# A change to a kernel

A Trainium2 kernel in raw Bass. Each change is traced through the code before it is run; then its result is given, and at the end why.

## The inputs

From the reference program:

~~~python
kernel_name = 'mk_metaformer_d2_conv_nhwc128_r2_1d9582'
~~~

The reference program's inputs, by name, type and shape:

~~~text
x: float32 [1, 128, 128, 64]
L0_conv_mask: float32 [1, 128, 128]
L0_conv_gamma: float32 [64]
L0_conv_beta: float32 [64]
L0_conv_Wq: float32 [64, 128]
L0_conv_Wk: float32 [64, 128]
L0_conv_Wv: float32 [64, 128]
L0_conv_Wb: float32 [64, 4]
L0_conv_Wu: float32 [64, 128]
L0_conv_bu: float32 [128]
L0_conv_Wo: float32 [128, 64]
L0_conv_bo: float32 [64]
L0_ffn_W: float32 [64, 64]
L0_ffn_V: float32 [64, 64]
L0_ffn_gamma: float32 [64]
L0_ffn_beta: float32 [64]
L1_conv_in_w: float32 [256, 64]
L1_conv_conv_w: float32 [128, 4]
L1_conv_conv_b: float32 [128]
L1_conv_x_w: float32 [36, 128]
L1_conv_dt_w: float32 [128, 4]
L1_conv_dt_b: float32 [128]
L1_conv_A_log: float32 [128, 16]
L1_conv_D: float32 [128]
L1_conv_out_w: float32 [64, 128]
L1_ffn_router_w: float32 [64, 8]
L1_ffn_router_b: float32 [8]
L1_ffn_expert_w: float32 [8, 64, 64]
L1_ffn_expert_b: float32 [8, 64]
~~~

## The kernel

This version passes the check below. Parts that the changes do not touch are left out, as marked.

~~~python
import numpy as np
from contextlib import ExitStack
import concourse.bass as bass
from concourse import mybir
F32 = mybir.dt.float32
BF16 = mybir.dt.bfloat16
I32 = mybir.dt.int32
ACT = mybir.ActivationFunctionType
ALU = mybir.AluOpType
AX = mybir.AxisListType
S = 128
Q = 128
# ... lines 13 to 15 left out
GT = GR * Q
# ... lines 17 to 21 left out
def need(eng, sem, count):
    if not (isinstance(count, int) and count <= 0):
        eng.wait_ge(sem, count)
# ... lines 25 to 68 left out
def norm_stage(nc, c, name, var_scale, var_add, evacuate, halves=1, twice=False, load=None, more_loads=None,
               more_sets=None, before=None, use=None, keep=None):
    CR, RING = 8, 4
# ... lines 72 to 75 left out
    GPC = 1 if paired else R // GR
    wide = 2 if twice else halves
    with ExitStack() as ctx:
# ... lines 79 to 152 left out
        def _(act):
            def step(i, k, j, has):
# ... lines 155 to 164 left out
                if has(3):
                    for b in range(GPC):
                        g = (k - 3) * GPC + b
                        act.wait_ge(turned, g + 1)
                        slot = ((j - 3) * GPC + b) % RING
                        at = ((j - 3) * GPC + b) // RING
                        turn = g // RING if i is None else GPC * i + at
                        evacuate(*((g, ps[:, slot, :], slot, turn) if keep is not None else
                                   (g, ps[:, slot, :]))).then_inc(taken, 1)
# ... lines 174 to 196 left out
        def _(pe):
            def step(i, k, j, has):
                if has(2):
                    slot = (j - 2) % RING
                    pe.wait_ge(scaled, k - 1)
                    for b in range(GPC):
                        need(pe, taken, (k - 2) * GPC + b - RING + 1)
                        bank = ps[:, ((j - 2) * GPC + b) % RING, :]
                        for r in range(GR):
                            block_in = out[:, slot, b * GR + r, :, :].rearrange("q a d -> q (a d)")
# ... lines 207 to 217 left out
            if before is not None:
                before()
            run(pe, step, use is not None)
def attention_stage(nc, c, A, x_in):
    with ExitStack() as ctx:
# ... lines 223 to 245 left out
        def set_constants(done):
            nc.gpsimd.memset(ones[:, :], 1.0).then_inc(done, 1)
# ... lines 248 to 269 left out
        with ExitStack() as bctx:
# ... lines 271 to 284 left out
            norm_stage(nc, c, "at_n", 1.0 + 1e-5, 1e-5 * 1e-6, evacuate, load=x_in, more_loads=load_weights,
                       more_sets=set_constants, before=wake, use=pair)
# ... lines 287 to 290 left out
            copied, masked, turned, mask_turned, done = (sem(n) for n in ("copied", "masked", "turned", "mask_turned", "done"))
# ... lines 292 to 306 left out
            def _(dve):
                dve.wait_ge(mask_turned, 1)
                nc.vector.tensor_copy(maskT[:, :], pst[:, 0:128]).then_inc(done, 1)
                nc.vector.tensor_copy(bo_all[:, :], pst[:, 128:128 + D]).then_inc(done, 1)
                nc.vector.tensor_scalar(mask[:, :], mask[:, :], 1.0, NEG, ALU.subtract, ALU.mult).then_inc(masked, 1)
                nc.vector.tensor_scalar(wo[:, :], wo[:, :], 0.5, None, ALU.mult).then_inc(done, 1)
                dve.wait_ge(masked, 1)
                dve.wait_ge(turned, 1)
                for h in range(HEADS):
                    nc.vector.tensor_tensor(bias[:, h, :], psb[:, h, :], mask[:, :], ALU.add).then_inc(done, 1)
                dve.wait_ge(done, 3 + HEADS)
# ... lines 318 to 331 left out
def attention_rows(nc, c, xT, xg, wq, wk, wvu, wo, bo_all, maskT, bias):
    with ExitStack() as ctx:
        def sb(name, shape, dt=F32):
            return ctx.enter_context(nc.sbuf_tensor(name, shape, dt))
        qT, kT, gate = sb("ar_qT", [128, 2, GT]), sb("ar_kT", [128, 2, GT]), sb("ar_gate", [128, 2, GT])
# ... lines 337 to 440 left out
        def _(dve):
# ... lines 442 to 452 left out
            def apply_gate(r, j, g, k):
# ... lines 454 to 456 left out
                nc.vector.scalar_tensor_tensor(out=og[:, j % 2, :], in0=gate[:, k, tile(j)], scalar=1.0, in1=o_T,
# ... lines 458 to 505 left out
        def _(act):
# ... lines 507 to 514 left out
            def take_u(g, k):
                act.wait_ge(u_made, g + 1)
                need(act, gated, GR * (g - 1))
                nc.scalar.activation(gate[:, k, :], ps_p[:, :], ACT.Tanh, scale=0.5).then_inc(u_taken, 1)
# ... lines 519 to 530 left out
            def step(r, j, g, k, has, pair):
                if has(1):
                    exponentiate(r - 1, (j - 1) % GR)
                if j == 0 and has(0) and not (isinstance(g, int) and g == 0):
# ... lines 535 to 545 left out
def recurrence_stage(nc, c, W, V, gamma, beta, later_loads):
# ... lines 547 to 549 left out
    assert CH * L == T
    with ExitStack() as ctx:
# ... lines 552 to 574 left out
        def clear_corners(done):
            for m in (wd, vd):
                nc.gpsimd.memset(m[0:D, D:2 * D], 0.0).then_inc(done, 1)
                nc.gpsimd.memset(m[D:2 * D, 0:D], 0.0).then_inc(done, 1)
# ... lines 579 to 654 left out
        with ExitStack() as sctx:
# ... lines 656 to 669 left out
            def drive(pe, slot, j, first=False):
                return nc.tensor.matmul(pu[:, slot, 0:HALF], lhsT=wT[:, :], rhs=at(n, j), start=True, stop=first)
# ... lines 672 to 674 left out
            def at(tile, j):
                return tile[:, j, :] if isinstance(j, int) else tile[:, bass.ds(j, 1), :].rearrange("p a c -> p (a c)")
            @block.tensor
            def _(pe):
                def step(t, slot, before, summed, stepped):
                    if t is not None:
                        pe.wait_ge(stepped, t)
                    nc.tensor.matmul(pu[:, slot, 0:HALF], lhsT=vT[:, :], rhs=before, start=False,
                                     stop=True).then_inc(summed, 1)
                def drive_strand(t, v, first=False):
                    return nc.tensor.matmul(strand_bank(t, v), lhsT=wT[:, :], rhs=n[:, t % L, strand[v]], start=True,
                                            stop=first)
                def add_strand(t, v, before):
                    nc.tensor.matmul(strand_bank(t, v), lhsT=vT[:, :], rhs=before, start=False,
                                     stop=True).then_inc(summed[v], 1)
                for v in range(2):
                    drive_strand(0, v, first=True).then_inc(summed[v], 1)
# ... lines 692 to 730 left out
            def _(act):
                nc.scalar.preload_act_table_set("sigmoid_and_others")
                def step(t, slot, out, summed, stepped):
                    act.wait_ge(summed, t + 1)
                    nc.scalar.activation(out, pu[:, slot, 0:HALF], ACT.Sigmoid, bias=cc[:, :]).then_inc(stepped, 1)
# ... lines 736 to 772 left out
        with ExitStack() as octx:
            DEEP = 4
            ring = octx.enter_context(nc.sbuf_tensor("rn_ring", [128, DEEP, GR, Q], F32))
# ... lines 776 to 788 left out
                    group(k, k)
                with act.Fori(1, groups // DEEP) as i:
                    for k in range(DEEP):
                        group(DEEP * i + k, k)
            @block.tensor
            def _(pe):
                def group(g, k):
                    pe.wait_ge(copied, g + 1)
                    need(pe, added, 2 * (g - DEEP + 1))
                    for j in range(GR):
                        ins = nc.tensor.transpose(ps[:, k, j, :, :].rearrange("p a d -> p (a d)"),
                                                  ring[:, k, j, :], c.ident[:, :])
                    ins.then_inc(turned, 1)
                for k in range(DEEP):
                    group(k, k)
                with pe.Fori(1, groups // DEEP) as i:
                    for k in range(DEEP):
                        group(DEEP * i + k, k)
            @block.vector
            def _(dve):
                with dve.Fori(0, groups // DEEP) as i:
                    for k in range(DEEP):
                        g = DEEP * i + k
                        dve.wait_ge(turned, g + 1)
                        for half in range(2):
                            rows = c.x[:, bass.ds(g * GR + half * (S // 2), GR), :]
                            nc.vector.tensor_tensor(rows, rows, ps[:, k, :, half, :], ALU.add).then_inc(added, 1)
                dve.wait_ge(added, 2 * groups)
INNER, STATES, RANK, TAPS = 128, 16, 4, 4
TC = 1024
HALF = TC // 2
RING = 4
# ... lines 821 to 828 stand in the diff
FLAT = STATES * TC // 128
BLOCKS = TC // Q
class ScanWeights:
    def __init__(self, nc, ctx, W):
        def sb(name, shape):
            return ctx.enter_context(nc.sbuf_tensor(name, shape, F32))
        self.nc, self.W = nc, W
        self.inx, self.inz = sb("sw_inx", [INNER, D]), sb("sw_inz", [INNER, D])
        self.cw, self.xw = sb("sw_cw", [INNER, TAPS]), sb("sw_xw", [RANK + BCW, INNER])
        self.dtw, self.al, self.ow = sb("sw_dtw", [RANK, INNER]), sb("sw_al", [INNER, STATES]), sb("sw_ow", [D, INNER])
        self.cb, self.db, self.dd = sb("ss_cb", [INNER, 1]), sb("ss_db", [INNER, 1]), sb("ss_D", [INNER, 1])
    def load(self, sp, loaded):
        W, n = self.W, 0
        with self.nc.allow_non_contiguous_dma(reason="512 weights"):
            for dst, src in ((self.inx[:, :], W["in_w"][0:INNER, :]), (self.inz[:, :], W["in_w"][INNER:2 * INNER, :]),
                             (self.cw[:, :], W["conv_w"]), (self.cb[:, :], col_of(W["conv_b"])),
                             (self.xw[:, :], W["x_w"]), (self.dtw[:, :], W["dt_w"].rearrange("d r -> r d")),
                             (self.db[:, :], col_of(W["dt_b"])), (self.al[:, :], W["A_log"]),
                             (self.dd[:, :], col_of(W["D"])), (self.ow[:, :], W["out_w"])):
                sp.dma_start(dst, src).then_inc(loaded, 16)
                n += 16
        return n
def state_space_stage(nc, c, w, y_scratch, rows, nd, split):
    with ExitStack() as ctx:
        def sb(name, shape, dt=F32):
            return ctx.enter_context(nc.sbuf_tensor(name, shape, dt))
        k = dict(
            taps=sb("ss_taps", [128, 2, 2, INNER]),
            z=sb("ss_wz", [D, INNER]), bc=sb("ss_wbc", [INNER, BCW]), dt=sb("ss_wdt", [INNER, INNER]),
            out=sb("ss_wout", [INNER, D]), cb=w.cb, db=w.db, dd=w.dd, dg=sb("ss_dg", [INNER, INNER]), A=sb("ss_A", [INNER, STATES]),
            sel=sb("ss_sel", [128, STATES], BF16))
        zero = sb("ss_zero", [D, PAD + 1])
# ... lines 861 to 910 left out
                                            tp[:, way, pair, :, :].rearrange("p a d -> p (a d)"), c.ident[:, :])
                nc.tensor.transpose(ps[0:D, 1, 0:128], inz[:, :], c.ident[:, :])
                nc.tensor.transpose(ps[:, 1, 128:128 + D], ow[:, :], c.ident[0:D, 0:D])
                nc.tensor.transpose(ps[:, 1, 256:256 + RANK + BCW], xw[:, :], c.ident[0:RANK + BCW, 0:RANK + BCW])
                nc.tensor.matmul(ps[:, 2, 0:128], lhsT=xw[0:RANK, :], rhs=dtw[:, :], start=True,
                                 stop=True).then_inc(turned, 1)
        with ExitStack() as nctx:
            SLOTS = 4
            turned_n = nctx.enter_context(nc.sbuf_tensor("ss_turned", [128, SLOTS, GT], F32))
            kept = [c.sem("ss_kept%d" % j) for j in range(SLOTS)]
            edged = c.sem("ss_edged")
            def evacuate(g, ps, slot, turn):
                need(nc.scalar, kept[slot], turn if isinstance(turn, int) and turn <= 0 else 32 * turn)
                return nc.scalar.copy(turned_n[:, slot, :], ps)
            def keep(sp, taken):
                with nc.allow_non_contiguous_dma(reason="the zeros beside the first and the last token"):
                    for at in (0, T + PAD + 1):
                        sp.dma_start(nd[:, at:at + PAD + 1 - (at > 0)], zero[:, 0:PAD + 1 - (at > 0)]).then_inc(edged, 16)
                for g in range(NG // 2):
                    sp.wait_ge(taken, g + 1)
                    both = nd[:, PAD + 1 + 2 * g * GT:PAD + 1 + 2 * (g + 1) * GT].rearrange("d (p a q) -> d p a q", a=2, q=Q)
                    for a in range(2):
                        sp.dma_start(both[:, :, a, :], turned_n[a * D:(a + 1) * D, g % SLOTS, :].rearrange(
                            "d (p q) -> d p q", q=Q)).then_inc(kept[g % SLOTS], 16)
                sp.wait_ge(edged, 32)
                for j in range(SLOTS):
                    sp.wait_ge(kept[j], 16 * (NG // SLOTS))
            norm_stage(nc, c, "ss_n", 1.0, 1e-6, evacuate, keep=keep)
        state_scan(nc, c, nd, k, y_scratch, rows, split)
class Way:
    def __init__(self, back, by_v, by_a, before):
        self.back, self.v, self.a, self.before = back, by_v, by_a, before
# ... lines 943 to 955 stand in the diff
        if r >= size:
            return n * STATES + units(self)[r - size] + 1
        w = self.before if isinstance(n, int) and n == self.start else self
        if w is None:
            return 0
        last = [units(w)[q] for q in range(len(units(w))) if q % ring(w) == r]
        return (n - 1) * STATES + last[-1] + 1 if last else 0
def state_scan(nc, c, nd, k, y_scratch, rows, split):
    U = STATES
    forward = Way(False, BY_VECTOR[0], BY_SCALAR[0], None)
# ... lines 966 to 972 stand in the diff
        def sem(name):
            return c.sem("s_" + name)
        ns = sb("n", [128, 2, TC + 2 * PAD])
        xc, dt, dtx = sb("xc", [128, 2, TC]), sb("dt", [128, 2, TC]), sb("dtx", [128, 2, TC])
        bcs = sb("bcs", [128, 2, TC], BF16)
        brow = sb("brow", [BCW, TC])
        flat, rest = sb("flat", [128, FLAT]), sb("rest", [128, FLAT])
        parts = sb("parts", [128, 3, FLAT], BF16)
        h, hc = sb("h", [128, RING, TC]), sb("hc", [128, RING, TC])
        cc = sb("cc", [128, C_RING, TC])
        dA = sb("dA", [128, 5, TC])
        bb, dbx = sb("bb", [128, B_RING, TC]), sb("dbx", [128, B_RING, TC])
        ta, tb, tc = (sb(s, [128, TC]) for s in ("ta", "tb", "tc"))
        state, zero = sb("state", [128, STATES]), sb("zero", [128, 1])
        yo = sb("yo", [128, TC])
        bT, dtxT = sb("bT", [128, 2, BLOCKS, STATES]), sb("dtxT", [128, BLOCKS, INNER])
        sT = sb("sT", [128, TURN_RING, BLOCKS, INNER])
        zs = sb("zs", [128, 2, TC])
        yf = sb("yf", [128, TC])
        bank = lambda name: ctx.enter_context(nc.psum_tensor("s_" + name, [128, TC], F32))
        p_u = [bank("pu0"), bank("pu1")]
        p_y, p_p = bank("py"), bank("pp")
        b_made, v_injected, g_injected, v_decayed, g_decayed, scanned, kept, read, summed, half_summed = (
            sem(s) for s in ("b_made", "v_inj", "g_inj", "v_dec", "g_dec", "scanned", "kept", "read", "summed",
                             "half_summed"))
        (conv, conv_taken, z_made, z_copied, z_taken, dt_made, relu_made, abs_made, e_made, u_made, log_made, lost_made,
         sum_made, dt_summed, dt_done, dtx_done, bc_made, y_taken, y_joined, y_gated, projected,
         x_done, y_stored, y_loaded, zeroed) = (
            sem(s) for s in ("conv", "conv_t", "z", "z_c", "z_t", "dt", "relu", "abs", "e", "u", "log", "lost",
                             "sum", "dt_s", "dt_d", "dtx", "bc", "y_t", "y_j", "y_g",
                             "proj", "x_d", "y_st", "y_ld", "zero"))
        r_copied, r_stored, f_loaded, high, remained, middle, lowest, p_stored = (
            sem(s) for s in ("r_copied", "r_stored", "f_loaded", "high", "remained", "middle", "lowest", "p_stored"))
        bt_made, bt_taken, x_turned, xt_taken, scaled, turned_in = (
            sem(s) for s in ("bt_made", "bt_taken", "x_turned", "xt_taken", "scaled", "turned_in"))
# ... lines 1008 to 1010 left out
        b_spread = [sem("b_spread%d" % j) for j in range(B_RING)]
        block = ctx.enter_context(nc.Block())
        halves = [slice(0, HALF), slice(HALF, TC)]
        def after(w, n, par, s, nxt):
            return (w, n, par, s) if s < U else (nxt, n + 1, 1 - par, s - U)
        def base(m):
            return (ALL - 1 - m) * TC if m >= NC else m * TC
        def run(eng, unit, prepare=lambda w: (), tail=lambda w: (), own=lambda w: ()):
            def chunk(w, n, par, first=False, last=False):
                before = w.before if first else w
                nxt = w if not last else backward if w is forward else None
                for s in range(U):
                    unit(w, n, par, s, before, nxt)
                    if nxt is not None:
                        for at, step in prepare(nxt):
                            if at == s:
                                step(nxt, n + 1, 1 - par)
                    if before is not None:
                        for at, step in tail(before):
                            if at == s:
                                step(before, n - 1, 1 - par)
                    for at, step in own(w):
                        if at == s:
                            step(w, n, par)
            for _, step in prepare(forward):
                step(forward, 0, 0)
            for w in (forward, backward):
                chunk(w, w.start, 0, first=True)
                chunk(w, w.start + 1, 1)
                with eng.Fori(1, NC // 2 - 1) as i:
                    chunk(w, 2 * i + w.start, 0)
                    chunk(w, 2 * i + (w.start + 1), 1)
                chunk(w, w.start + NC - 2, 0)
# ... lines 1044 to 1057 stand in the diff
                        ins.then_inc(z_made, 1)
                return step
# ... lines 1060 to 1069 stand in the diff
                        at = PAD + off + hf.start
                        ins = nc.tensor.matmul(p_p[:, hf], lhsT=k["taps"][:, int(w.back), pair, :],
                                               rhs=ns[:, par, at:at + HALF], start=(pair == 0), stop=(pair == 1))
                    if hf.start:
                        ins.then_inc(conv, 1)
# ... lines 1075 to 1083 stand in the diff
                return step
            def in_out(hf):
                def step(w, m, par):
                    pe.wait_ge(conv_taken, m + 1)
                    ins = nc.tensor.matmul(p_p[0:BCW, hf], lhsT=k["bc"][:, :], rhs=xc[:, par, hf], start=True, stop=True)
                    if hf.start:
                        ins.then_inc(bc_made, 1)
# ... lines 1091 to 1096 stand in the diff
                ins.then_inc(bt_made, 1)
            def turn_x(w, m, par):
                pe.wait_ge(dtx_done, m + 1)
                for j in range(BLOCKS):
                    ins = nc.tensor.transpose(p_p[:, j * Q:(j + 1) * Q], dtx[:, par, j * Q:(j + 1) * Q], c.ident[:, :])
                ins.then_inc(x_turned, 1)
            def turn_in(w, n, par, s):
                r = w.a.index(s)
                pe.wait_ge(scaled, w.upto(A, n) + r + 1)
                need(pe, scanned, n * U + s - 1)
                for j in range(BLOCKS):
                    ins = nc.tensor.transpose(p_u[s % 2][:, j * Q:(j + 1) * Q], sT[:, r % TURN_RING, j, :], c.ident[:, :])
                ins.then_inc(turned_in, 1)
            def spread_b(w, n, par, s):
                if s == w.v[0]:
                    pe.wait_ge(p_loaded[par], 8 * (n + 2 - par))
                need(pe, scanned, n * U + s - 1)
                for hf in halves:
                    ins = nc.tensor.matmul(p_u[s % 2][:, hf],
                                           lhsT=k["sel"][:, s:s + 1].to_broadcast([128, 128]),
                                           rhs=bcs[:, par, hf], start=True, stop=True)
                ins.then_inc(b_made, 1)
            def total(w, n, par, s):
                if s == 0 and w.of(n) is forward:
                    need(pe, y_taken, 2 * n)
                elif s == 0:
                    need(pe, y_gated, n - NC)
                pe.wait_ge(read, n * U + s + 1)
                for hf in halves:
                    ins = nc.tensor.matmul(p_y[:, hf], lhsT=c.ident[:, :], rhs=hc[:, s % RING, hf],
                                           start=(s == 0), stop=(s == U - 1))
                    if s == U - 1 and not hf.start:
                        ins.then_inc(half_summed, 1)
                ins.then_inc(summed, 1)
            def add_input(hf):
                def step(w, n, par):
                    nc.tensor.matmul(p_y[:, hf], lhsT=k["dg"][:, :], rhs=xc[:, par, hf], start=False, stop=False)
                return step
            def add_forward(hf):
                def step(w, n, par):
                    pe.wait_ge(y_loaded, 16 * (n - NC + 1))
                    ins = nc.tensor.matmul(p_y[:, hf], lhsT=c.ident[:, :], rhs=yf[:, hf], start=False, stop=False)
                    if hf.start:
                        ins.then_inc(y_joined, 1)
                return step
# ... lines 1142 to 1148 stand in the diff
                    ins = nc.tensor.matmul(p_p[:, j * D:(j + 1) * D], lhsT=yo[:, j * Q:(j + 1) * Q],
                                           rhs=k["out"][:, :], start=True, stop=True)
                ins.then_inc(projected, 1)
            def unit(w, n, par, s, before, nxt):
                if before is None and s == 0 and s in w.v:
                    spread_b(w, 0, 0, 0)
                mw, m, mpar, ms = after(w, n, par, s + 1, nxt)
                if mw is not None and ms in mw.v:
                    spread_b(mw, m, mpar, ms)
                if mw is not None and ms in mw.a:
                    turn_in(mw, m, mpar, ms)
                if s >= LAG_SUM:
                    total(w, n, par, s - LAG_SUM)
                elif before is not None:
                    total(before, n - 1, 1 - par, s - LAG_SUM + U)
            a, b = halves
# ... lines 1165 to 1172 stand in the diff
            run(pe, unit, prepare.get, tail.get, own.get)
            for s in range(U - LAG_SUM, U):
                total(backward, ALL - 1, 1, s)
            project(backward, ALL - 1, 1)
        @block.scalar
        def _(act):
            def take_z(w, n, par):
                act.wait_ge(z_made, n - NC + 1)
                need(act, y_gated, n - NC - 1)
                nc.scalar.copy(zs[:, par, :], p_p[:, :]).then_inc(z_copied, 1)
            def silu_x(w, m, par):
                act.wait_ge(conv, m + 1)
                need(act, summed, U * (m - 2) + 1)
                need(act, dtx_done, m - 1)
                nc.scalar.activation(xc[:, par, :], p_p[:, :], ACT.Silu, bias=k["cb"][:, :]).then_inc(conv_taken, 1)
                if isinstance(m, int) and m == 0:
                    exp_log_tables()
            def silu_z(w, m, par):
                act.wait_ge(z_copied, m - NC + 1)
                nc.scalar.activation(zs[:, par, :], zs[:, par, :], ACT.Silu).then_inc(z_taken, 1)
            def exp_log_tables(*_):
                nc.scalar.preload_act_table_set("natural_log_exp_and_others")
            def softplus_relu(w, m, par):
                act.wait_ge(dt_made, m + 1)
                need(act, dt_summed, m)
                nc.scalar.activation(tc[:, :], p_p[:, :], ACT.Relu, bias=k["db"][:, :]).then_inc(relu_made, 1)
            def softplus_abs(w, m, par):
                need(act, lost_made, m)
                nc.scalar.activation(ta[:, :], p_p[:, :], ACT.Abs, bias=k["db"][:, :]).then_inc(abs_made, 1)
            def softplus_exp(w, m, par):
                act.wait_ge(abs_made, m + 1)
                act.wait_ge(relu_made, m + 1)
# ... lines 1205 to 1212 left out
            def take_dt(w, m, par):
                act.wait_ge(dt_summed, m + 1)
                need(act, v_decayed, w.upto(DEC, m - 1))
                need(act, g_decayed, w.upto(G, m - 1))
                nc.scalar.copy(dt[:, par, :], p_p[:, :]).then_inc(dt_done, 1)
            def bc_rows(w, m, par):
                act.wait_ge(bc_made, m + 1)
                need(act, r_stored, 16 * m)
                nc.scalar.copy(brow[:, :], p_p[0:BCW, :]).then_inc(r_copied, 1)
                act.wait_ge(r_copied, m + 1)
                nc.scalar.dma_start(rows[int(w.back)][bass.ds(m - w.start, 1), :, :].rearrange("a r t -> (a r) t"), brow[:, :]).then_inc(r_stored, 16)
            def take_columns_b(w, m, par):
                act.wait_ge(bt_made, m + 1)
                nc.scalar.copy(bT[:, par, :, :].rearrange("p j s -> p (j s)"), p_p[:, 0:BLOCKS * STATES]).then_inc(bt_taken, 1)
            def take_turned_x(w, m, par):
                act.wait_ge(x_turned, m + 1)
                need(act, scaled, w.upto(A, m))
                nc.scalar.copy(dtxT[:, :, :].rearrange("p j d -> p (j d)"), p_p[:, :]).then_inc(xt_taken, 1)
            def scale(w, n, par, s):
                r = w.a.index(s)
                if r == 0:
                    act.wait_ge(bt_taken, n + 1)
                    act.wait_ge(xt_taken, n + 1)
                need(act, turned_in, w.upto(A, n) + r + 1 - TURN_RING)
# ... lines 1237 to 1247 left out
            def decay_v(w, n, par, s):
                if s == w.d[0]:
                    act.wait_ge(dt_done, n + 1)
                need(act, scanned, w.past(DEC, n, s, lambda v: v.decay_ring))
                nc.scalar.activation(dA[:, w.d.index(s) % w.decay_ring, :], dt[:, par, :], ACT.Exp,
                                     scale=k["A"][:, s:s + 1]).then_inc(v_decayed, 1)
            def decay_g(n, par, s):
                need(act, scanned, n * U + s - 1)
                nc.scalar.activation(p_u[s % 2][:, :], dt[:, par, :], ACT.Exp,
                                     scale=k["A"][:, s:s + 1]).then_inc(g_decayed, 1)
            def keep(w, n, s):
                act.wait_ge(scanned, n * U + s + 1)
                e = 0 if w.back else TC - 1
                nc.scalar.copy(state[:, s:s + 1], h[:, s % RING, e:e + 1]).then_inc(kept, 1)
            def take_y(w, m, par):
                need(act, y_stored, 16 * m)
                act.wait_ge(half_summed, m + 1)
                nc.scalar.copy(yo[:, halves[0]], p_y[:, halves[0]]).then_inc(y_taken, 1)
                act.wait_ge(summed, U * (m + 1))
                nc.scalar.copy(yo[:, halves[1]], p_y[:, halves[1]]).then_inc(y_taken, 1)
            def unit(w, n, par, s, before, nxt):
                if before is None and s == 0:
                    for j in range(DECAY_AHEAD):
                        if j in w.d:
                            decay_v(w, 0, 0, j)
                mw, m, mpar, ms = after(w, n, par, s + 1, nxt)
                if mw is not None and ms in mw.g:
                    decay_g(m, mpar, ms)
                mw, m, mpar, ms = after(w, n, par, s + DECAY_AHEAD, nxt)
                if mw is not None and ms in mw.d:
                    decay_v(mw, m, mpar, ms)
                if s >= 2:
                    keep(w, n, s - 2)
                elif before is not None:
                    keep(before, n - 1, s - 2 + U)
                mw, m, mpar, ms = after(w, n, par, s + SCALE_AHEAD, nxt)
                if mw is not None and ms in mw.a:
                    scale(mw, m, mpar, ms)
            first = [(1, silu_x), (4, bc_rows)]
# ... lines 1287 to 1293 stand in the diff
            run(act, unit, prepare.get, tail.get, own.get)
            silu_z(backward, ALL - 1, 1)
        @block.gpsimd
        def _(pool):
            def linear_and_log(w, m, par):
                pool.wait_ge(relu_made, m + 1)
                pool.wait_ge(log_made, m + 1)
                nc.gpsimd.tensor_tensor(tc[:, :], tc[:, :], tb[:, :], ALU.add).then_inc(sum_made, 1)
            def part_rest(w, m, par):
                pool.wait_ge(high, m + 1)
                need(pool, lowest, m)
                need(pool, middle, m)
                nc.gpsimd.tensor_tensor(rest[:, :], flat[:, :], parts[:, 0, :], ALU.subtract).then_inc(remained, 1)
            def part_low(w, m, par):
                pool.wait_ge(middle, m + 1)
                pool.wait_ge(remained, m + 1)
                nc.gpsimd.tensor_tensor(parts[:, 2, :], rest[:, :], parts[:, 1, :], ALU.subtract).then_inc(lowest, 1)
            def inject(w, n, par, s):
# ... lines 1312 to 1318 stand in the diff
            def read_c(n, s):
                pool.wait_ge(c_spread[s % C_RING], 16 * (n * (U // C_RING) + s // C_RING + 1))
                pool.wait_ge(scanned, n * U + s + 1)
                need(pool, summed, n * U + s + 1 - RING)
                nc.gpsimd.tensor_tensor(hc[:, s % RING, :], h[:, s % RING, :], cc[:, s % C_RING, :],
                                        ALU.mult).then_inc(read, 1)
            def unit(w, n, par, s, before, nxt):
                mw, m, mpar, ms = after(w, n, par, s + INJECT_AHEAD, nxt)
                if mw is not None and ms in mw.g:
                    inject(mw, m, mpar, ms)
                if s:
                    read_c(n, s - 1)
                elif before is not None:
                    read_c(n - 1, U - 1)
            nc.gpsimd.memset(zero[:, :], 0.0).then_inc(zeroed, 1)
            nc.gpsimd.memset(bcs[:, :, :], 0.0).then_inc(zeroed, 1)
            prepare = [(8, part_rest), (9, linear_and_log), (10, part_low)]
            assert min(forward.g) >= INJECT_AHEAD
            run(pool, unit, lambda w: prepare)
            read_c(ALL - 1, U - 1)
        @block.vector
        def _(dve):
            def lost(w, m, par):
                dve.wait_ge(u_made, m + 1)
                dve.wait_ge(e_made, m + 1)
                nc.vector.scalar_tensor_tensor(out=p_p[:, :], in0=ta[:, :], scalar=1.0, in1=p_p[:, :],
                                               op0=ALU.subtract, op1=ALU.subtract).then_inc(lost_made, 1)
            def step_sum(w, m, par):
                dve.wait_ge(sum_made, m + 1)
                dve.wait_ge(lost_made, m + 1)
                nc.vector.tensor_tensor(p_p[:, :], tc[:, :], p_p[:, :], ALU.subtract).then_inc(dt_summed, 1)
            def dt_x(w, m, par):
                dve.wait_ge(dt_done, m + 1)
                need(dve, v_injected, w.upto(V, m - 1))
                need(dve, g_injected, w.upto(G, m - 1))
                nc.vector.tensor_tensor(dtx[:, par, :], p_p[:, :], xc[:, par, :], ALU.mult).then_inc(dtx_done, 1)
            def gate(w, m, par):
                need(dve, projected, m - NC)
                if isinstance(m, int) and m == NC:
                    dve.wait_ge(y_stored, 16 * NC)
                dve.wait_ge(z_taken, m - NC + 1)
                dve.wait_ge(summed, U * (m + 1))
                nc.vector.tensor_tensor(yo[:, :], p_y[:, :], zs[:, par, :], ALU.mult).then_inc(y_gated, 1)
            def add_x(w, m, par):
                dve.wait_ge(projected, m - NC + 1)
                rows = TC // Q
                xr = c.x[:, bass.ds(m * -rows + (ALL - 1) * rows, rows), :]
                nc.vector.tensor_tensor(xr, xr, p_p[:, 0:rows * D].rearrange("p (r d) -> p r d", d=D),
                                        ALU.add).then_inc(x_done, 1)
            def inject(w, n, par, s):
                if s == w.v[0]:
                    dve.wait_ge(dtx_done, n + 1)
                dve.wait_ge(b_made, w.upto(V, n) + w.v.index(s) + 1)
                nc.vector.tensor_tensor(p_u[s % 2][:, :], p_u[s % 2][:, :], dtx[:, par, :],
                                        ALU.mult).then_inc(v_injected, 1)
            def unit(w, n, par, s, before, nxt):
                if before is None and s == 0 and s in w.v:
                    inject(w, 0, 0, 0)
                u = n * U + s
                flow = lambda t: t[:, ::-1] if w.back else t[:, :]
                need(dve, kept, u + 1 - RING)
                need(dve, read, u + 1 - RING)
                if s in w.d:
                    r = w.d.index(s)
                    dve.wait_ge(v_decayed, w.upto(DEC, n) + r + 1)
                    if s in w.a:
                        dve.wait_ge(turned_in, w.upto(A, n) + w.a.index(s) + 1)
                    else:
                        dve.wait_ge(v_injected, w.upto(V, n) + w.v.index(s) + 1)
                    decays, inputs = dA[:, r % w.decay_ring, :], p_u[s % 2][:, :]
                else:
                    r = w.g.index(s)
                    dve.wait_ge(g_injected, w.upto(G, n) + r + 1)
                    dve.wait_ge(g_decayed, w.upto(G, n) + r + 1)
                    decays, inputs = p_u[s % 2][:, :], dbx[:, r % B_RING, :]
                begun = zero[:, 0:1] if isinstance(n, int) and n == w.start else state[:, s:s + 1]
                nc.vector.tensor_tensor_scan(out=flow(h[:, s % RING, :]), data0=flow(decays), data1=flow(inputs),
                                             initial=begun, op0=ALU.mult, op1=ALU.add).then_inc(scanned, 1)
                mw, m, mpar, ms = after(w, n, par, s + 1, nxt)
                if mw is not None and ms in mw.v:
# ... lines 1399 to 1405 stand in the diff
        @block.sync
        def _(sp):
            way_of = lambda m: backward if m >= NC else forward
            def load_n(m):
                if m >= 2:
                    sp.wait_ge(conv, m - 1)
                need(sp, z_made, m - NC - 1)
                W_ = TC + 2 * PAD
                for half in range(2):
                    sp.dma_start(ns[half * D:(half + 1) * D, m % 2, :],
                                 nd[:, base(m) + 1 - half:base(m) + 1 - half + W_]).then_inc(n_loaded[m % 2], 16)
            def spread_row(dst, m, row, spread):
                src = rows[m // NC][m % NC, row, :].rearrange("(a t) -> a t", a=1).to_broadcast([128, TC])
                sp.dma_start(dst, src).then_inc(spread, 16)
            def spread_c(n, s):
                if s == 0:
                    sp.wait_ge(r_stored, 16 * (n + 1))
                need(sp, read, n * U + s + 1 - C_RING)
                spread_row(cc[:, s % C_RING, :], n, STATES + s, c_spread[s % C_RING])
            def spread_b(n, s):
                w = way_of(n)
# ... lines 1427 to 1433 stand in the diff
                need(sp, remained, m)
                src = rows[m // NC][m % NC, 0:STATES, :].rearrange("r (b t) -> (r b) t", t=FLAT)
                sp.dma_start(flat[:, :], src).then_inc(f_loaded, 16)
            def store_parts(m):
                sp.wait_ge(lowest, m + 1)
                sp.dma_start(split[m // NC][m % NC, :, :, :].rearrange("k s (b t) -> (s b) k t", t=FLAT),
                             parts[:, :, :]).then_inc(p_stored, 16)
            def load_parts(m):
                sp.wait_ge(p_stored, 16 * (m + 1))
                need(sp, b_made, way_of(m).upto(V, m - 1))
                sp.dma_start(bcs[0:3 * STATES, m % 2, :],
                             split[m // NC][m % NC, :, :, :].rearrange("k s t -> (k s) t")).then_inc(p_loaded[m % 2], 16)
            def store_y(n):
                sp.wait_ge(y_taken, 2 * n + 2)
                sp.dma_start(y_scratch[:, base(n):base(n) + TC], yo[:, :]).then_inc(y_stored, 16)
            def load_y(n):
                if n == NC:
                    sp.wait_ge(y_stored, 16 * NC)
                need(sp, y_joined, n - NC)
                sp.dma_start(yf[:, :], y_scratch[:, base(n):base(n) + TC]).then_inc(y_loaded, 16)
            load_n(0)
            load_n(1)
            sp.wait_ge(zeroed, 2)
            load_flat(0)
            store_parts(0)
            load_parts(0)
            for s in range(4):
                if s in forward.g:
                    spread_b(0, s)
            for n in range(ALL):
                last = n == ALL - 1
                for s in range(U):
                    if s == 8 and 0 < n <= NC:
                        store_y(n - 1)
                    if n >= NC and s == (10 if n == NC else 3):
                        load_y(n)
                    m, ms = n + (s + 4) // U, (s + 4) % U
                    if m < ALL and ms in way_of(m).g:
                        spread_b(m, ms)
                    spread_c(n, s)
                    if s == 8 and not last:
                        load_flat(n + 1)
                    if s == 13 and not last:
                        store_parts(n + 1)
                    if s == 14 and not last:
                        load_parts(n + 1)
                    if s == 11 and n + 2 < ALL:
                        load_n(n + 2)
EXPERTS = 8
def experts_stage(nc, c, W, out):
    SLOTS = 4
    with ExitStack() as ctx:
# ... lines 1486 to 1496 left out
        def set_ones(done):
            nc.gpsimd.memset(we[D:128, :, :], 0.0).then_inc(done, 1)
# ... lines 1499 to 1532 left out
        norm_stage(nc, c, "ex_n", 1.0, 1e-5, evacuate, more_loads=load_weights, more_sets=set_ones, before=router_there,
# ... lines 1534 to 1721 left out
~~~

## The check

Each version is built for the chip and then run in the instruction-level simulator with its race detector on. The run must end, and the outputs must be finite and agree with the reference within bounds. A version can fail by a data race, a semaphore race, a deadlock, NaN or inf, wrong values, a read of memory that it has not written, or a refusal by the build. The simulator fills memory that was never written with NaN and refuses most reads of bytes that still belong to an earlier tile.

## Change 1, to the kernel above

~~~diff
--- before.py
+++ after.py
@@ -821,8 +821,8 @@
 C_RING, B_RING, TURN_RING = 4, 2, 2
 DECAY_AHEAD, INJECT_AHEAD, SCALE_AHEAD, LAG_SUM = 3, 2, 3, 4
 BY_VECTOR = ((0, 1, 4, 7, 8, 11, 13, 15),
-             (0, 1, 3, 4, 6, 8, 9, 11, 12, 14))
-BY_SCALAR = ((3, 5, 9, 12), ())
+             (0, 1, 3, 6, 7, 9, 12, 13, 15))
+BY_SCALAR = ((3, 5, 9, 12), (4, 10))
 NC = T // TC
 PAD = 4
 BCW = 2 * STATES
@@ -943,13 +943,18 @@
         self.start = before.start + NC if before is not None else 0
         self.d = tuple(sorted(by_v + by_a))
         self.g = tuple(s for s in range(STATES) if s not in self.d)
-        self.decay_ring = 4 if len(self.d) % 4 == 0 else 5
+        self.decay_ring = 5 if len(self.d) % 5 == 0 else 4
     def of(self, n):
         return self.before if isinstance(n, int) and self.before is not None and n <= self.start else self
     def upto(self, units, n, each=1):
         w = self.of(n)
         per = len(units(w)) // each
         done = NC * (len(units(w.before)) // each) if w.before is not None else 0
+        return n * per + (done - w.start * per)
+    def spreads(self, n, slot):
+        w = self.of(n)
+        per = len(range(slot, len(w.g), B_RING))
+        done = NC * len(range(slot, len(w.before.g), B_RING)) if w.before is not None else 0
         return n * per + (done - w.start * per)
     def past(self, units, n, s, ring):
         r, size = units(self).index(s), ring(self)
@@ -966,7 +971,6 @@
     backward = Way(True, BY_VECTOR[1], BY_SCALAR[1], forward)
     ALL = 2 * NC
     V, A, DEC, G = (lambda w: w.v), (lambda w: w.a), (lambda w: w.d), (lambda w: w.g)
-    assert forward.a and not backward.a
     with ExitStack() as ctx:
         def sb(name, shape, dt=F32):
             return ctx.enter_context(nc.sbuf_tensor("s_" + name, shape, dt))
@@ -1044,14 +1048,12 @@
                 chunk(w, w.start + NC - 1, 1, last=True)
         @block.tensor
         def _(pe):
-            def bc_taken(w, m):
-                pe.wait_ge(*((bt_taken, m + 1) if w is forward else (r_copied, m + 1)))
             def gate_in(hf):
                 def step(w, n, par):
                     last = isinstance(n, int) and n == ALL - 1
                     pe.wait_ge(r_copied, ALL if last else n + 2)
                     if last:
-                        pe.wait_ge(dtx_done, ALL)
+                        pe.wait_ge(xt_taken, ALL)
                     ins = nc.tensor.matmul(p_p[:, hf], lhsT=k["z"][:, :],
                                            rhs=ns[0:D, par, PAD + hf.start:PAD + hf.stop], start=True, stop=True)
                     if hf.start:
@@ -1060,10 +1062,7 @@
             def convolve(hf):
                 def step(w, m, par):
                     pe.wait_ge(n_loaded[par], 16 * (m + 2 - par))
-                    if w is forward or (isinstance(m, int) and m == NC):
-                        need(pe, xt_taken, m)
-                    else:
-                        pe.wait_ge(dtx_done, m)
+                    need(pe, xt_taken, m)
                     if w.back:
                         need(pe, x_done, m - NC - 2)
                     for pair, off in enumerate((1, 3) if w.back else (0, -2)):
@@ -1075,9 +1074,7 @@
                 return step
             def step_size(hf):
                 def step(w, m, par):
-                    bc_taken(w, m)
-                    if w.back:
-                        need(pe, z_copied, m - NC)
+                    pe.wait_ge(bt_taken, m + 1)
                     ins = nc.tensor.matmul(p_p[:, hf], lhsT=k["dt"][:, :], rhs=xc[:, par, hf], start=True, stop=True)
                     if hf.start:
                         ins.then_inc(dt_made, 1)
@@ -1091,6 +1088,8 @@
                 return step
             def columns_b(w, m, par):
                 pe.wait_ge(r_copied, m + 1)
+                if w.back:
+                    need(pe, z_copied, m - NC)
                 for j in range(BLOCKS):
                     ins = nc.tensor.matmul(p_p[:, j * STATES:(j + 1) * STATES], lhsT=xc[:, par, j * Q:(j + 1) * Q],
                                            rhs=k["bc"][:, 0:STATES], start=True, stop=True)
@@ -1142,7 +1141,7 @@
             def project(w, m, par):
                 end = lambda count, most: min(count, most) if isinstance(m, int) else count
                 pe.wait_ge(y_gated, m - NC + 1)
-                pe.wait_ge(dtx_done, end(m + 3, ALL))
+                pe.wait_ge(xt_taken, end(m + 3, ALL))
                 pe.wait_ge(z_copied, end(m - NC + 2, NC))
                 need(pe, x_done, m - NC)
                 for j in range(TC // Q):
@@ -1165,8 +1164,8 @@
             shared = [(0, convolve(a)), (1, convolve(b)), (2, in_out(a)), (3, in_out(b))]
             prepare = {
                 forward: shared + [(4, columns_b), (6, step_size(a)), (6, step_size(b)), (13, turn_x)],
-                backward: shared + [(5, step_size(a)), (6, step_size(b))]}
-            tail = {forward: (), backward: [(13, project)]}
+                backward: shared + [(5, columns_b), (6, step_size(a)), (6, step_size(b)), (13, turn_x)]}
+            tail = {forward: (), backward: [(14, project)]}
             add = [(8, add_input(a)), (9, add_input(b))]
             own = {forward: add,
                    backward: [(4, gate_in(a)), (4, gate_in(b))] + add + [(10, add_forward(a)), (11, add_forward(b))]}
@@ -1287,7 +1286,7 @@
             rest_of = [(7, part_high), (7, softplus_relu), (7, softplus_abs), (8, softplus_exp), (8, softplus_one),
                        (8, softplus_log), (9, part_middle), (11, take_dt)]
             prepare = {forward: first + [(5, take_columns_b)] + rest_of + [(14, take_turned_x)],
-                       backward: first + rest_of}
+                       backward: first + [(6, take_columns_b)] + rest_of + [(14, take_turned_x)]}
             tail = {forward: [(LAG_SUM - 1, take_y)], backward: [(1, silu_z)]}
             tables = [(1, exp_log_tables)]
             own = {forward: tables, backward: tables + [(5, take_z)]}
@@ -1312,7 +1311,7 @@
                 r = w.g.index(s)
                 if r == 0:
                     pool.wait_ge(dtx_done, n + 1)
-                pool.wait_ge(b_spread[r % B_RING], 16 * (w.upto(G, n, B_RING) + r // B_RING + 1))
+                pool.wait_ge(b_spread[r % B_RING], 16 * (w.spreads(n, r % B_RING) + r // B_RING + 1))
                 need(pool, scanned, w.past(G, n, s, lambda v: B_RING))
                 nc.gpsimd.tensor_tensor(dbx[:, r % B_RING, :], dtx[:, par, :], bb[:, r % B_RING, :],
                                         ALU.mult).then_inc(g_injected, 1)
@@ -1399,7 +1398,7 @@
                     inject(mw, m, mpar, ms)
             dve.wait_ge(zeroed, 2)
             prepare = [(9, lost), (10, step_sum), (12, dt_x)]
-            tail = {forward: (), backward: [(LAG_SUM - 1, gate), (14, add_x)]}
+            tail = {forward: (), backward: [(LAG_SUM - 1, gate), (15, add_x)]}
             run(dve, unit, lambda w: prepare, tail.get)
             gate(backward, ALL - 1, 1)
             add_x(backward, ALL - 1, 1)
@@ -1427,7 +1426,11 @@
                 r = w.g.index(s)
                 if r == 0:
                     sp.wait_ge(r_stored, 16 * (n + 1))
-                need(sp, g_injected, w.upto(G, n) + r + 1 - B_RING)
+                if r >= B_RING:
+                    sp.wait_ge(g_injected, w.upto(G, n) + r - B_RING + 1)
+                elif n:
+                    last = range(r, len(way_of(n - 1).g), B_RING)[-1]
+                    sp.wait_ge(g_injected, w.upto(G, n) - len(way_of(n - 1).g) + last + 1)
                 spread_row(bb[:, r % B_RING, :], n, s, b_spread[r % B_RING])
             def load_flat(m):
                 sp.wait_ge(r_stored, 16 * (m + 1))
~~~

### Trace

1. Hunks in order.
 - Constants: backward vector units become (0,1,3,6,7,9,12,13,15) and scalar units (4,10).
 - `Way`: `decay_ring` becomes 5 only for a multiple of 5, else 4; `spreads` is new (per-slot `b_spread` counts); the assert on empty backward `a` goes.
 - `bc_taken` goes; `gate_in`, `convolve`, `step_size`, `columns_b` and `project` get other waits around `p_p`.
 - The PE backward schedule gains `columns_b` at 5 and `turn_x` at 13; `step_size(a)` moves to 6 and `project` to 14.
 - ACT backward gains `take_columns_b` at 6 and `take_turned_x` at 14.
 - Pool `inject` waits on `spreads`; DVE `add_x` moves to 15; SP `spread_b` gets new `g_injected` waits for `bb`.

2. Unit sets. Forward d = 0,1,3,4,5,7,8,9,11,12,13,15 (12), g = 2,6,10,14. Backward d = 0,1,3,4,6,7,9,10,12,13,15 (11), g = 2,5,8,11,14 (5). Forward ring: 12 % 5 = 2, so 4, as before. Backward: 11 % 5 = 1, so 4. `dA` has 5 slots, so indices 0..3 fit. `p_u[s % 2]` still alternates, as U = 16.

3. Does an 11-unit chunk on a ring of 4 overwrite a live `dA` slot? The prior chunk ends with q=8,9,10 in slots 0,1,2 and q=7 in slot 3. `past` picks `last[-1]` with q % 4 == r. Next r=0 waits for scan 12, r=1 for scan 13, r=2 for scan 15, r=3 for scan 10. Those are the last readers. At n = NC `before` supplies q=8..11 (s=11,12,13,15) with the same ring. Each slot is guarded.

4. Can those waits hang ACT? `decay_v` for next s=0 is issued at ACT unit 13 and wants scan 12; for s=1 at 14, scan 13; for s=3 at the next chunk's unit 0, scan 15. Scan 13 needs `kept` 10, and keep(11) was issued at ACT 13, giving 12. Scan 15 needs `kept` 12, and keep(13) went out at ACT 15. Inside the chunk, s=15 (r=10) is issued at 12 and wants scan 9. No scan needs an ACT instruction behind its waiter.

5. Five g units on two `bb` slots: slots run 0,1,0,1,0 and then 0 again. SP at r=0 of the next chunk: `last` = range(0,5,2)[-1] = 4, so the wait is upto-5+5 = upto, the injection of s=14. At r=1, `last` = 3 and the wait is upto-1. At r>=2, upto+r-1 is the injection two back. At n = NC the previous chunk has 4: r=0 gives 4NC-1 and r=1 gives 4NC, correct. For n = NC+1, `upto` is 5(NC+1)+4NC-5NC = 4NC+5, correct.

6. Semaphore counts: backward slot 0 gets 3 spreads per chunk and slot 1 gets 2. `spreads(NC, j)` takes `of` = forward: 2NC. `spreads(NC+1, 0)` = 3(NC+1)+2NC-3NC = 2NC+3; slot 1 gives 2NC+2. With `r // B_RING + 1` the waits are 1,1,2,2,3 beyond base. A slot's next spread waits for the injection that consumed its previous one, so each `b_spread` has only one DMA in flight, and 16 means landed.

7. Does SP hang at its unit 14? It waits for inject(14), issued at Pool unit 12 before read_c(11). That needs the spread from SP unit 10, scan 8 through `past` (r=4 gives units[2]), and reads to 10, whose `cc` rows went out by SP unit 10. SP then issues spread_c(14) and `load_parts`. No loop. `dbx` slot 0 for next s=2 waits for scan 14 through `last` = index 4; scan 14 needs only reads up to 11.

8. `p_p` through a middle backward chunk n, m = n+1. Convolve at 0,1 waits `xt_taken` m and `x_done` m-NC-2 = n-NC-1, which is the add of n-2. `in_out` waits `conv_taken`. `gate_in` at 4 waits `r_copied` n+2. `columns_b` at 5 waits `r_copied` m+1 and `z_copied` m-NC = n+1-NC, which take_z(n) at ACT 5 gives. `step_size` waits `bt_taken` m+1. The `z_copied` wait removed from `step_size` is thus inherited through `columns_b`. At m = NC its count is 0 and is skipped, rightly, since no z exists yet.

9. Later half: `turn_x` waits `dtx_done` m+1, after both ACT's copy and DVE's read of `p_p`. project(n-1) waits `xt_taken` (n-1)+3 = n+2, exactly the copy of chunk n+1, then add_x at DVE 15. For n = ALL-1 the count caps at ALL, and `z_copied` caps at NC. The final project needs `x_done` NC-1, supplied by add_x(ALL-2).

10. Last chunk has no convolve, so gate_in(ALL-1) has no direct `x_done` wait, while add_x(ALL-3) now sits one unit later. Can PE overwrite `p_p` early? In PE unit 4, total(n,0) runs first with `need(pe, y_gated, n - NC)`; gate(n-1) is issued by DVE at unit 3, after add_x(n-2). The Trainium skill's PSUM page states that the VectorE queue is strict FIFO, and the VectorE page that the next op starts after the pipe empties unless reads race a fresh write. The gate's completion therefore follows add_x.

11. Do the new PE waits make a cycle? PE 5 needs ACT 5; ACT 5 needs scan 3 at most; the spread for 6 precedes `columns_b` in PE 5. PE 6 needs ACT 6, where decay_v(9) wants scan 3 and keep(4) wants scan 4, fed by turn_in(4) at PE 3 and scale(4) at ACT 1. PE 13 needs dt_x at DVE 12, whose inject(13) uses PE 12's spread. PE 14 needs ACT 14, which wants scan 13; spread 15 precedes `project`. DVE 15's inject of next s=0 needs PE 15, behind project, behind nothing of DVE 15. Convolve at PE 0 wants add_x of DVE 15, whose inputs were issued by PE 15. Closed at every trip.

12. New scalar units: scale(4) at ACT 1, scale(10) at ACT 7, `sT` slots 0,1. r=0 at NC waits `turned_in` 4NC-1, the forward r=2 transpose. In later chunks r=0 waits upto-1, slot 0's last use. `dtxT` is single: `take_turned_x` needs `scaled` upto(A,m). `bT[par]` is rewritten on ACT after that engine waited, through chunk m-1, for all scales up to m-2. `dtx[par]`: dt_x(m) follows `dt_made`, issued by PE after turn_x(m-1), and TensorE matmuls complete in program order. The body of `scale` is left out; its printed calls pass `w`, and the indices match.

13. Values and legality: `columns_b` produces B columns in natural token order, and `turn_in` restores natural order; `flow` reverses both scan inputs alike. Matmul and transpose shapes are those of the forward way, within `p_p`'s two banks. DVE chooses `turned_in` for s in `w.a`, with base 4NC. `load_parts` waits `b_made` upto(V, m-1), with 9 per backward chunk. No buffer grows.

14. Weighing. No open fault remains. The riskiest access is the reused `bb` slot 0 across a chunk edge, closed by `last = range(r, len(way_of(n - 1).g), B_RING)[-1]`; next is the last `gate_in`, closed by the `y_gated` need in `total`. The forecast is that the version passes, with the unseen `scale` lines as the residual doubt.

Verdict before the run: it passes the check (chance of passing: 87 in 100).

### Result

The version passed the check. It also gave the right result on a Trainium2 chip.

## Why change 1 passed

A near version failed with a data race:

~~~text
RaceCondition: Single-core race (core 0)
WRITE(s_bb) without proper synchronization with prior op READ(s_bb) which is Pool instruction #859, but this WRITE is only synchronized with Pool instructions through #857. The current op is SDMA packets on HWDGE queue of SP (qSPDynamicHW) engines 0,1,2,3,4,5,6,7,8,9,10,11,12,13,14,15 (#593 on engine 0).
Prior Instruction I-9658 :  PL TensorTensor wait:S[s_scanned]>=265 out=[dt.float32@s_dbx_set:[[2048, 128], [1, 1024]]] in=[dt.float32@s_dtx_set:[[2048, 128], [1, 1024]], dt.float32@s_bb_set:[[2048, 128], [1, 1024]]] op=AluOpType.mult  update:S[s_g_inj]++1
[cut]
~~~

From that version to this one:

~~~diff
--- before.py
+++ after.py
@@ -944,5 +944,5 @@
         self.d = tuple(sorted(by_v + by_a))
         self.g = tuple(s for s in range(STATES) if s not in self.d)
-        self.decay_ring = 4 if len(self.d) % 4 == 0 else 5
+        self.decay_ring = 5 if len(self.d) % 5 == 0 else 4
     def of(self, n):
         return self.before if isinstance(n, int) and self.before is not None and n <= self.start else self
@@ -951,4 +951,9 @@
         per = len(units(w)) // each
         done = NC * (len(units(w.before)) // each) if w.before is not None else 0
+        return n * per + (done - w.start * per)
+    def spreads(self, n, slot):
+        w = self.of(n)
+        per = len(range(slot, len(w.g), B_RING))
+        done = NC * len(range(slot, len(w.before.g), B_RING)) if w.before is not None else 0
         return n * per + (done - w.start * per)
     def past(self, units, n, s, ring):
@@ -1307,5 +1312,5 @@
                 if r == 0:
                     pool.wait_ge(dtx_done, n + 1)
-                pool.wait_ge(b_spread[r % B_RING], 16 * (w.upto(G, n, B_RING) + r // B_RING + 1))
+                pool.wait_ge(b_spread[r % B_RING], 16 * (w.spreads(n, r % B_RING) + r // B_RING + 1))
                 need(pool, scanned, w.past(G, n, s, lambda v: B_RING))
                 nc.gpsimd.tensor_tensor(dbx[:, r % B_RING, :], dtx[:, par, :], bb[:, r % B_RING, :],
@@ -1422,5 +1427,9 @@
                 if r == 0:
                     sp.wait_ge(r_stored, 16 * (n + 1))
-                need(sp, g_injected, w.upto(G, n) + r + 1 - B_RING)
+                if r >= B_RING:
+                    sp.wait_ge(g_injected, w.upto(G, n) + r - B_RING + 1)
+                elif n:
+                    last = range(r, len(way_of(n - 1).g), B_RING)[-1]
+                    sp.wait_ge(g_injected, w.upto(G, n) - len(way_of(n - 1).g) + last + 1)
                 spread_row(bb[:, r % B_RING, :], n, s, b_spread[r % B_RING])
             def load_flat(m):
~~~

Five backward `g` units (2, 5, 8, 11, 14) share two `bb` slots, so slot 0 is used by r=4 and then again by r=0 of the next chunk. The old wait, `need(sp, g_injected, w.upto(G, n) + r + 1 - B_RING)`, looks back exactly two injections. At n = NC+1, r=0 that is 4NC+4, which covers r=3 only, while the last reader of slot 0 is injection 4NC+5.

The message fits this. In `past`, r=4 gives 16n + 8 + 1, and 265 is n=16, s=14. Pool issues `part_low`, `read_c` of 10, then this injection. SP's earlier wait on `lowest` in `store_parts` reaches `part_low`, which matches #857 against #859. NC = 16 is therefore likely.

The passing line `last = range(r, len(way_of(n - 1).g), B_RING)[-1]` yields 4, and the wait becomes 4NC+5. The forward way has four units, so looking back two was right there, and at n = NC both forms give 4NC-1.

The rule comes from the code: where SP's DMA rewrites a slot that Pool reads, its wait must cover that slot's own last reader. The message confirms it.

The trace in hindsight. The forecast was right. Step 5 decided it: "the wait is upto-5+5 = upto, the injection of s=14" recounts correctly, and step 14 named this as the riskiest access. Steps 2 to 13 were recounted against the printed lines, among them ring 4 for eleven decays, the 2NC+3 and 2NC+2 bases, `xt_taken` n+2 and `turned_in` 4NC-1. No count or conclusion among them is false, but step 10 misreports the VectorE page: the exception the page gives is that a next op that is not held starts earlier, and its stale reads on one engine are a separate warning. The order of `add_x` before `gate` rests there on the strict FIFO queue. Step 12 left the body of `scale` open as unseen; the pass in the simulator settles the ordering doubt there, and the reported chip run gave the right result. The near version on a chip was not run.

To carry over. When a change makes the number of units per chunk no longer a multiple of the ring size, recompute for each slot its last reader in the previous chunk. A wait that looks back exactly one ring length then names another slot's reader at the chunk edge.
